# A change to a kernel

A Trainium2 kernel in raw Bass. Each change is traced through the code before it is run; then its result is given, and at the end why.

## The inputs

From the reference program:

~~~python
kernel_name = 'mk_gnn_resnorm_d4_gnn_r32_91e878'
~~~

The reference program's inputs, by name, type and shape:

~~~text
x: float32 [3125, 128]
src: int32 [53125]
dst: int32 [53125]
edge_attr_16: float32 [53125, 16]
edge_type_8: int32 [53125]
L0_gnn_node_proj_w: float32 [128, 128]
L0_gnn_node_proj_b: float32 [128]
L0_gnn_edge_W: float32 [2, 8, 128, 128]
L0_gnn_edge_b: float32 [2, 8, 128]
L0_gnn_gru_wih: float32 [2, 384, 128]
L0_gnn_gru_whh: float32 [2, 384, 128]
L0_gnn_gru_bih: float32 [2, 384]
L0_gnn_gru_bhh: float32 [2, 384]
L0_gnn_out_w: float32 [128, 128]
L0_gnn_out_b: float32 [128]
L1_gnn_W1: float32 [8, 128, 128]
L1_gnn_root1: float32 [128, 128]
L1_gnn_b1: float32 [128]
L1_gnn_W2: float32 [8, 128, 128]
L1_gnn_root2: float32 [128, 128]
L1_gnn_b2: float32 [128]
L1_gnn_W3: float32 [8, 128, 128]
L1_gnn_root3: float32 [128, 128]
L1_gnn_b3: float32 [128]
L1_gnn_res_w: float32 [128, 128]
L1_gnn_res_b: float32 [128]
L2_gnn_W: float32 [128, 128]
L2_gnn_b: float32 [128]
L3_gnn_W1: float32 [160, 128]
L3_gnn_b1: float32 [128]
L3_gnn_W2: float32 [128, 128]
L3_gnn_b2: float32 [128]
~~~

## The kernel

This version passes the check below. Parts that the changes do not touch are left out, as marked.

~~~python
from contextlib import ExitStack
import numpy as np
import concourse.bass as bass
from concourse import mybir
F32 = mybir.dt.float32
I32 = mybir.dt.int32
U8 = mybir.dt.uint8
ALU = mybir.AluOpType
ACT = mybir.ActivationFunctionType
AX = mybir.AxisListType
ds = bass.ds
P = 128
NODES = 3125
EDGES = 53125
NB = 26
NP = NB * P
TB = 25
NV = TB * P
BS = 126
NU = TB * BS
CB = 4
CH = CB * BS
NCH = -(-TB // CB)
SLOTS = 4
T = 8
A = 16
TC = T + A
G = 8
GE = G * P
NG = -(-EDGES // GE)
# ... lines 31 to 37 left out
QS = 5
NQ = TB * QS
# ... lines 40 to 43 left out
CAP = QS * SPAN
WD = 21
WT = WD * T
NW = -(-NODES // WD)
NWP = TB * (BS // WD)
PIECE = NWP // 6
PIECES = NWP // PIECE
INV_PIECES = 7
GW = 12
NTRI = -(-NW // 3)
NGRP = -(-NW // GW)
RECORD_COLS = 4 * P + 4
FAR_CODE = 32767
RECS = NQ * P
RS, DS, SS, XS, NS = 6, 4, 4, 6, 3
RANKS = TB * CAP
YW = 5
YN = YW * WD
NYB = NU // YN
YU = -(-NYB // CB)
# ... lines 64 to 71 stand in the diff
LAG = 5
# ... lines 73 to 78 stand in the diff
           + [f"edge1_{t}" for t in range(T)]
           + [f"{s}{l}_{g}" for l in range(2) for s in ("wih", "whh") for g in "rzn"] + ["out", "res"]
# ... lines 81 to 84 left out
B_NAMES = (["proj"] + [f"{s}{l}_{g}" for l in range(2) for s in ("bih", "bhh") for g in "rzn"]
           + [f"both{l}_{g}" for l in range(2) for g in "rz"]
           + ["out", "res", "b0", "b1", "b2", "gcn", "mlp1", "mlp2", "eps"])
B_AT = {n: i for i, n in enumerate(B_NAMES)}
DST_ROWS, SRC_ROWS, SB_ROWS = slice(96, 96 + TC), slice(32, 32 + A), slice(64, 64 + TB)
TYPE_ROWS, COUNT_ROWS = slice(96, 96 + T), slice(64, 96 + TC)
# ... lines 91 to 93 left out
        self.eng, self.sem, self.base, self.j = eng, sem, 0, 0
# ... lines 95 to 117 left out
def graph_kernel(nc, xT_d, dst_rows_d, dst_d, src_d, typ_d, mark_d, w_d, b_d, iota_d, out_d):
    with ExitStack() as ctx:
# ... lines 120 to 122 left out
        def q(name):
            if name not in sems:
                sems[name] = ctx.enter_context(nc.semaphore(name))
            return sems[name]
        def after(eng, name, run, count):
            eng.wait_ge(q(name), TOTALS[name] * (run - FIRST_RUN.get(name, 0)) + count)
# ... lines 129 to 134 left out
        def slot_wait(eng, name, slots, run, n, i, each=16):
            s = i % slots
            eng.wait_ge(q(f"{name}_{s}"), each * ((run - 1) * len(range(s, n, slots)) + i // slots + 1))
# ... lines 138 to 140 left out
        x1_d = nc.dram_tensor("chunks", (RECS + RS * P, RECORD_COLS), F32).ap()
# ... lines 142 to 145 left out
        inv_d = nc.dram_tensor("inverse_counts", (T, NU), F32).ap()
        inv_rows = inv_d.rearrange("t (n one) -> (t n) one", one=1)
        ps = ctx.enter_context(nc.psum_tensor("ps", [P, 8, 512], F32))
# ... lines 149 to 153 left out
        res = sb("res", [P, NV])
        acc = sb("acc", [P, NP])
# ... lines 156 to 173 left out
        with ExitStack() as loop_buffers:
            def one(name, shape, dt=F32):
                return loop_buffers.enter_context(nc.sbuf_tensor(name, shape, dt))
# ... lines 177 to 185 left out
            far_lo = one("far_lo", [P, G])
            far_w = one("far_w", [P, G])
            spaces = one("spaces", [P, 4 * NT])
            own_row = one("own_row", [P, NT])
            sent = one("sent", [P, 3, G])
            marks = one("marks", [P, 2, G, MC])
            onehot = one("onehot", [P, 2, G, P])
            lane1h = one("lane1h", [P, 2, G, P])
            sb1h = one("sb1h", [P, 2, TB * (G + 1)])
            sb_seen = one("sb_seen", [P, 2, TB * (G + 1)])
            sb_go = one("sb_go", [P, TB * (G + 1)])
            rank_prod = one("rank_prod", [P, TB * G])
# ... lines 198 to 204 stand in the diff
        with ExitStack() as slot_buffers:
            def kept(name, shape, dt=F32):
# ... lines 207 to 212 left out
            deg_part = kept("deg_part", [P, NQ])
# ... lines 214 to 222 left out
            with ExitStack() as gcn_buffers:
# ... lines 224 to 232 left out
                sums = three("sums", [P, 2, P + A])
# ... lines 234 to 256 left out
        tmp_flat = tmp[:].rearrange("p a b -> p (a b)")
        agg = [agg_rows[:, i, :].rearrange("p (t n) -> p t n", t=T) for i in range(2)]
        inv = [tmp_flat[:, i * T * GW * WD:(i + 1) * T * GW * WD].rearrange("p (t n) -> p t n", t=T) for i in range(2)]
        spare = agg_rows[:].rearrange("p a b -> p (a b)")
        rec_flat = rec[:].rearrange("p a b -> p (a b)")
        mark = rec_flat[:, 0:SUB * WIDE].rearrange("p (s c) -> p s c", s=SUB)
        dummy = shot[:].rearrange("p a b -> p (a b)")[0:1, SS * SPAN - RECORD_COLS:]
# ... lines 264 to 268 left out
        srow_u8 = lst[:, 2400:2400 + P].bitcast(U8).rearrange("p (a b) -> p a b", a=4)
        starts_here = lst[:, 3 * NWP * 4:3 * NWP * 4 + NWP]
# ... lines 271 to 277 stand in the diff
        (cell_n, seen, before_w, chunk0, chunk1, cells, starts, origin, ends) = [
            lst[0:TB, i * 160:i * 160 + NWP] for i in range(9)]
# ... lines 280 to 283 left out
        def wt(name, n=1):
            return w[:, W_AT[name]:W_AT[name] + n * P]
# ... lines 286 to 291 left out
        def chunk(buf, c):
            return buf[:, c * CH:c * CH + width(c)]
        def bank(i, c):
            return ps[:, i, 0:width(c)]
# ... lines 296 to 334 left out
        def record_got(eng, i):
            s = i % GR
            eng.wait_ge(q(f"x1_stored_{s}"), 16 * (5 * len(range(s, NQ, XS)) + 2 * (i // GR + 1)))
        def record_put(eng, v):
            s = v % XO
            eng.wait_ge(q(f"rec_got_{s}"), 16 * (5 * len(range(s, NW, RS)) + v // XO + 1))
        def odd_groups(buf):
            return buf.rearrange("p (n two c) -> p two n c", two=2, c=G)[:, 1]
        def plan(k):
            at = [(i, 0, "tile", i) for i in range(NQ)]
            for v in range(NW):
                turn = next(r for r, limit in enumerate(LIMITS) if v < limit)
                first = LIMITS[turn - 1] if turn else 0
                step = TB / (LIMITS[turn] - first)
# ... lines 349 to 355 stand in the diff
        def woven(k):
            for kind, n in plan(k):
                yield kind, n
                if kind == "sums" and n % GW == 4 and n >= GW:
                    yield "transform", n // GW - 1
            yield "transform", NGRP - 1
        def joined():
            for k in (3, 4, 5):
                body = plan(k)
                last_tile = body.index(("tile", NQ - 1))
                assert body[last_tile + 1][1] >= REUSED, body[last_tile + 1]
                early = 0
                for at, (kind, n) in enumerate(body):
# ... lines 369 to 372 left out
                    late = at - last_tile - 1
# ... lines 374 to 399 left out
        def attrs_sent(eng, k):
            eng.wait_ge(q("attr_sent"), 16 * G * (AT[k][-1] + 1))
        def marks_sent(eng, g):
            s = g % SUB
            eng.wait_ge(q(f"mark_sent_{s}"), 16 * G * (g // SUB + 1))
# ... lines 405 to 412 left out
        def _(eng):
# ... lines 414 to 420 left out
            eng.dma_start(w[:, P:W_AT["ident"]], w_d[:, P:W_AT["ident"]]).then_inc(q("loaded_rest"), 16)
            eng.dma_start(w[:, W_FIRST * P:], w_d[:, W_FIRST * P:]).then_inc(q("loaded_rest"), 16)
# ... lines 423 to 429 left out
            def lanes_load(k, s):
                eng.dma_start(srow[:, s % NS, :],
                              srow_d[s * QS * 4:(s + 1) * QS * 4, :].rearrange("c p -> (c p)").partition_broadcast(P))\
                   .then_inc(q(f"lanes_loaded_{s % NS}"), 16)
            def inv_load(gi):
                c0, c1 = grp_cols(gi)
                eng.dma_start(inv[gi % 2][:, :, 0:c1 - c0], inv_d[:, c0:c1].partition_broadcast(P))\
# ... lines 437 to 443 stand in the diff
                after(eng, "x1_evac", k, i + 1)
                cols = RECORD_COLS if k == 1 else 4 * P
                at = (n % TB * QS + n // TB) * P
                eng.dma_start(x1_d[at:at + P, 0:cols], xs[:, i % XS, 0:cols])\
                   .then_inc(q(f"x1_stored_{i % XS}"), 16)
                ahead = n // QS + NS - 1
# ... lines 450 to 452 left out
                elif n % QS == 0 and ahead < TB:
# ... lines 454 to 456 left out
                if k >= 4 and n in (27, 36):
                    after(eng, "agg_evac", k - 1, NTRI)
                    inv_load((n - 27) // 9)
                if 3 <= k < 5 and n == NQ - 1:
# ... lines 461 to 470 stand in the diff
                    lanes_load(2, s)
                after(eng, "gru_h", 0, NCH)
                attr_load(2)
            def second_layer():
                for kind, i in woven(2):
                    if kind == "tile":
                        store_tile(2, i)
                after(eng, "acc_evac", 2, NGRP)
                general(2)
# ... lines 480 to 494 left out
            def general(k):
                with bad(eng):
                    if k == GCN:
                        eng.wait_ge(q("gcn_rows"), YU)
                        for c in range(NYB):
                            eng.dma_start(gcn_table_d[c * YN:(c + 1) * YN, :], yrows[0:YN, c, :]).then_inc(q("gcn_stored"), 16)
                        eng.wait_ge(q("gcn_stored"), 16 * NYB)
                    for buf, d in ((gen_dst, dst_d), (gen_src, src_d), (gen_typ, typ_d)):
                        eng.dma_start(buf[:], d).then_inc(q("gen_loaded"), 16)
                    if k < GCN:
                        table_stores(k, gen_flat)
                    else:
                        with eng.Fori(0, NG) as g:
                            eng.wait_ge(q("gen_free"), g + (1 + (GCN - 1) * (NG + 1)))
                            eng.dma_start(gen_mark[:], mark_d[:, ds(g * (G * TC), G * TC)]).then_inc(q("gen_marks"), 16)
# ... lines 510 to 516 stand in the diff
                if g % 2 == 0 and g >= SUB:
# ... lines 518 to 523 stand in the diff
                with eng.Fori(0, NG) as g:
                    eng.wait_ge(q("far_free"), g + 1)
                    eng.dma_start(mark[:, 0, :], mark_d[:, ds(g * (G * TC), G * TC)]).then_inc(q("far_marks"), 16)
            eng.wait_ge(q("lanes_ready"), 1)
            eng.dma_start(srow_d.rearrange("(i c) p -> c i p", c=NQ), srow_u8[0:NQ]).then_inc(q("lanes_stored"), 16)
            eng.dma_start(x1_d[RECS:RECS + 1, :], dummy).then_inc(q("rows_cleared"), 16)
            eng.wait_ge(q("rows_cleared"), 32)
# ... lines 531 to 539 stand in the diff
            eng.dma_start(lists_d[1, 0:TB], origin).then_inc(q("lists_stored"), 16)
# ... lines 541 to 546 stand in the diff
            other_layers()
            eng.wait_ge(q("lanes_stored"), 32)
            def targets_load(c):
# ... lines 550 to 556 left out
            for v in range(NW - XO, NW):
# ... lines 558 to 561 left out
            for i in range(NQ):
                if i >= GR:
                    eng.wait_ge(q("gcn_sum"), i - GR + 1)
                eng.dma_start(grec[:, i % GR, 0:4 * P], x1_d[i * P:(i + 1) * P, 0:4 * P]).then_inc(q(f"x1_stored_{i % GR}"), 16)
# ... lines 566 to 570 left out
            for c in range(NCH):
                after(eng, "ln_out", 3, c + 1)
                eng.dma_start(chunk(out_d, c), chunk(x, c)).then_inc(q("out_stored"), 16)
            eng.wait_ge(q("out_stored"), 16 * NCH)
        @block.gpsimd
        def _(eng):
            def rows_of(buf, table, index, sem):
                eng.indirect_dma_start(buf, None, table, bass.IndirectOffsetOnAxis(ap=index, axis=0)).then_inc(sem, 16)
            def send_attrs(k, n):
                g = 2 * (AT[k][0] + n // G) + 1
                if n == 0:
# ... lines 582 to 588 stand in the diff
                st.did(eng.tensor_scalar(sent[:, 0, :], rank_f[:, tiles], float(CAP), 1e6, ALU.is_ge, ALU.mult))
                st.did(eng.tensor_scalar(sent[:, 1, :], src_sb[:, tiles], float(CAP), None, ALU.mult))
                st.settle()
                st.do(eng.tensor_tensor(sent[:, 1, :], sent[:, 1, :], sent[:, 0, :], ALU.add))
                st.do(eng.tensor_tensor(sent[:, 1, :], sent[:, 1, :], rank_f[:, tiles], ALU.add))
                st.did(eng.tensor_scalar(sent[:, 0, :], sent[:, 1, :], float(RANKS), None, ALU.is_ge))
# ... lines 595 to 599 left out
            def send_marks(g):
                s = g % SUB
                eng.wait_ge(q(f"mark_loaded_{s}"), 16 * (g // SUB + 1))
                for t in range(G):
                    c = g * G + t
                    eng.indirect_dma_start(attr_d, bass.IndirectOffsetOnAxis(ap=rank_to[:, c:c + 1], axis=0),
                                           mark[:, s, t * TC + T:(t + 1) * TC], None).then_inc(q(f"mark_sent_{s}"), 16)
            def general(k):
                weighted = 3 <= k < GCN
                table = gcn_table_d if k == GCN else table_rows
                with bad(eng):
                    eng.wait_ge(q("gen_idx"), k)
                    if k < GCN:
                        all_stored(eng, k)
                    with eng.Fori(0, NG) as g:
                        eng.wait_ge(q("gen_free"), g + (1 + (k - 1) * (NG + 1)))
                        eng.tensor_copy(gen_stage[:, 0, :], gen_row[:, ds(g * G, G)]).then_inc(q("gen_staged"), 1)
                        eng.tensor_copy(gen_stage[:, 1, :], gen_inv[:, ds(g * G, G)]).then_inc(q("gen_staged"), 1)
                        eng.wait_ge(q("gen_staged"), g * 2 + (2 + (k - 1) * 2 * NG))
                        eng.sem_inc(q("rows_known"), 1)
                        for t in range(G):
                            rows_of(gen_msg[:, t, :], table, gen_stage[:, 0, t:t + 1], q("gen_gathered"))
                        if weighted:
                            for t in range(G):
                                rows_of(gen_w[:, t:t + 1], inv_rows, gen_stage[:, 1, t:t + 1], q("gen_weights"))
            st = Steps(eng, q("pool_steps"))
            eng.wait_ge(q("rows_cleared"), 16)
            rows_of_ranks(0)
            for g in range(0, NG, 2):
# ... lines 629 to 645 stand in the diff
                            slot_wait(eng, "x1_stored", XS, k, NQ, i)
                    if v >= RS:
                        after(eng, "win_mm", k, v - RS + 1)
# ... lines 649 to 659 stand in the diff
                    general(k)
            after(eng, "acc_evac", 5, NGRP)
            for k in (3, 4, 5):
                general(k)
            eng.wait_ge(q("lanes_ready"), 2)
            for v in range(NW):
                after(eng, "x1_evac", 6, v + 1)
                eng.indirect_dma_start(x1_d, bass.IndirectOffsetOnAxis(ap=put_idx[:, v:v + 1], axis=0), xo[:, v % XO, :], None)\
                   .then_inc(q(f"rec_got_{v % XO}"), 16)
            general(GCN)
        @block.tensor
        def _(eng):
# ... lines 672 to 722 left out
            def general(k):
# ... lines 724 to 763 left out
            def gru(l, c):
# ... lines 765 to 768 left out
                    after(eng, "gru_cand", l, c - back + 1)
                for i, gate in enumerate("rz"):
# ... lines 771 to 783 stand in the diff
                elif k < 4 and c >= 2:
                    after(eng, "rows_kept", k, c - 1)
                for b in blocks_of(c):
                    j = b - c * CB
                    last = mm(ps[0:BS, ROW_BANKS[k][c % 2], j * P:(j + 1) * P], block_of(feed(k), b), wt("ident"),
                              start=True, stop=True, is_transpose=True)
                last.then_inc(q("rows_mm"), 1)
            def spread_slots(k, i):
# ... lines 792 to 798 stand in the diff
                    after(eng, "x1_evac", k, i - 2)
                elif k >= 4:
                    after(eng, "x1_evac", k - 1, NQ)
                after(eng, "shot", k, i + 1)
                for j in range(4):
                    last = mm(ps[:, STAGE1_BANKS[i % 3], j * P:(j + 1) * P], shot[0:BS, i % SS, j * P:(j + 1) * P],
                              hrow[0:BS, sb_, :], start=True, stop=True)
                last.then_inc(q("stage1_mm"), 1)
            def transform(k, gi):
                c0, c1 = grp_cols(gi)
                out = ps[:, 6 + gi % 2, 0:c1 - c0]
                after(eng, "agg_evac", k, min(4 * (gi + 1), NTRI))
                if gi >= 2:
                    after(eng, "acc_evac", k, gi - 1)
                elif k >= 4:
                    after(eng, "acc_evac", k - 1, NGRP)
                for t in range(T):
                    last = mm(out, wt(REL[k], T)[:, t * P:(t + 1) * P], agg[gi % 2][:, t, 0:c1 - c0], start=t == 0,
                              stop=k <= 2 and t == T - 1)
                if k >= 3:
                    last = mm(out, wt(f"root{k - 3}"), feed(k)[:, c0:c1], start=False, stop=True)
                last.then_inc(q("xf_mm"), 1)
            def sum_window(k, v):
                i = v // 3
                if v % 3 == 0 and i >= 2:
                    after(eng, "agg_evac", k, i - 1)
                elif v % 3 == 0 and k >= 4:
                    after(eng, "agg_evac", k - 1, NTRI)
                after(eng, "dhot", k, v + 1)
                slot_wait(eng, "rec_got", RS, k, NW, v)
                for j in range(4):
                    last = mm(ps[:, 4 + i % 2, (v % 3) * WT:(v % 3 + 1) * WT], rec[:, v % RS, j * P:(j + 1) * P],
# ... lines 831 to 844 stand in the diff
                for kind, n in woven(2):
                    if kind == "tile":
                        spread_slots(2, n)
                    elif kind == "sums":
                        sum_window(2, n)
                    else:
                        transform(2, n)
                after(eng, "acc_evac", 2, NGRP)
                general(2)
            def other_layers():
                for kind, k, n in joined():
# ... lines 856 to 867 left out
            def ln_center(r, c, bank_no):
                if c >= 2:
                    after(eng, "ln_kept", r, c - 1)
                mm(bank(bank_no, c), wt("center"), chunk(acc, c), start=True, stop=True).then_inc(q("ln_center"), 1)
# ... lines 872 to 877 left out
            def ln_spread(r, c, bank_no):
# ... lines 879 to 881 left out
                for b in blocks_of(c):
                    last = mm(in_chunk(ps[:, bank_no, :], c, b), stat[0:BS, 1, b:b + 1].to_broadcast([BS, P]),
# ... lines 884 to 888 left out
            for i in range(NCH):
                if i >= 2:
                    after(eng, "h_ready", 0, i - 1)
# ... lines 892 to 904 stand in the diff
            for j in range(4):
                last = mm(ps[0:NQ, 7, j * P:(j + 1) * P], src1[:, j * NQ:(j + 1) * NQ], wt("ident"), start=True, stop=True)
# ... lines 907 to 911 left out
            for i in range(NCH + 1):
                if i < NCH:
                    gru(0, i)
                if i >= 1:
# ... lines 916 to 922 stand in the diff
                    gru(1, i)
                if 1 <= i < NCH + 1:
# ... lines 925 to 928 left out
                    mm(bank(3, c), wt("out"), chunk(h, c), start=True, stop=True)\
# ... lines 930 to 947 left out
            for c in range(NCH):
                if c >= 2:
                    eng.wait_ge(q("res_used"), c - 1)
                mm(bank(6 + c % 2, c), wt("res"), chunk(x, c), start=True, stop=True).then_inc(q("res_mm"), 1)
# ... lines 952 to 1070 left out
        def _(eng):
# ... lines 1072 to 1081 left out
            def first_loop():
# ... lines 1083 to 1085 left out
                for g in range(NG):
# ... lines 1087 to 1099 left out
                    act(big[:, g % 2, :], away, ACT.Relu, scale=-1.0, bias=wt("ones")[:, 0:1])\
                        .then_inc(q("tile_ready"), 1)
            def keep_rows(k, c):
                after(eng, "rows_mm", k, c + 1)
# ... lines 1104 to 1109 stand in the diff
                    if i >= XS:
                        slot_wait(eng, "x1_stored", XS, k, NQ, i - XS)
                    elif k >= 4:
                        slot_wait(eng, "x1_stored", XS, k - 1, NQ, range(i, NQ, XS)[-1])
                    if k == 1:
                        act(xs[:, i % XS, 4 * P:RECORD_COLS], code[:, 4 * i:4 * i + 4], ACT.Copy)
                    act(xs[:, i % XS, 0:4 * P], ps[:, STAGE1_BANKS[i % 3], :], ACT.Copy).then_inc(q("x1_evac"), 1)
                def keep_sums(k, gi):
                    after(eng, "xf_mm", k, gi + 1)
                    c0, c1 = grp_cols(gi)
                    out, got = acc[:, c0:c1], ps[:, 6 + gi % 2, 0:c1 - c0]
                    if k <= 2:
                        act(out, got, ACT.Copy).then_inc(q("acc_evac"), 1)
                    else:
                        act(out, got, ACT.Identity, bias=bs(f"b{k - 3}")).then_inc(q("acc_evac"), 1)
                def keep_three(k, i):
                    gi = i // 4
                    if i % 4 == 0 and gi >= 2:
# ... lines 1128 to 1158 stand in the diff
                            keep_tile(j, n)
                        elif kind == "transform":
                            keep_sums(j, n)
                        elif kind == "turn":
# ... lines 1163 to 1167 left out
            def ln_square(r, c, bank_no):
# ... lines 1169 to 1171 left out
                act(tmp[:, c % 2, 0:width(c)], bank(bank_no, c), ACT.Square).then_inc(q("ln_sq"), 1)
# ... lines 1173 to 1175 left out
            def gru(l, i):
                if i < NCH:
# ... lines 1178 to 1180 left out
                    act(tmp[:, 2 + i % 2, 0:width(i)], bank(gate_banks(l, i)[0], i), ACT.Sigmoid, bias=bs(f"both{l}_r"))
                    act(tmp[:, 4 + i % 2, 0:width(i)], bank(gate_banks(l, i)[1], i), ACT.Sigmoid, bias=bs(f"both{l}_z"))\
                        .then_inc(q("gru_rz"), 1)
                    after(eng, "gru_cand", l, i + 1)
                    act(tmp[:, 6, 0:width(i)], tmp[:, 6, 0:width(i)], ACT.Tanh, bias=bs(f"bih{l}_n"))\
                        .then_inc(q("gru_n"), 1)
                    after(eng, "gru_mixed", l, i + 1)
                    act(chunk(h, i), tmp[:, 7, 0:width(i)], ACT.Relu).then_inc(q("gru_h"), 1)
            eng.wait_ge(q("loaded_x"), 3 * 16)
# ... lines 1190 to 1202 stand in the diff
                    keep_rows(2, i - 1)
            layer(2)
            attrs_sent(eng, 2)
# ... lines 1206 to 1218 left out
            for u in range(YU):
                n, m = len(y_unit(u)), nodes_of(y_unit(u)[-1])
                eng.wait_ge(q("gcn_mm"), u + 1)
                if m < BS:
# ... lines 1223 to 1225 left out
                    act(yrows[0:m, u * CB + n - 1, :], ps[0:m, 4 + u % 2, (n - 1) * P:n * P], ACT.Copy).then_inc(q("gcn_rows"), 1)
# ... lines 1227 to 1229 left out
            for v in range(NW):
# ... lines 1231 to 1233 left out
                act(xo[:, v % XO, 0:4 * P].rearrange("p (m s a) -> p s m a", s=4, a=A),
                    ps[:, STAGE1_BANKS[v % 3], :].rearrange("p (s m a) -> p s m a", s=4, a=A), ACT.Copy).then_inc(q("x1_evac"), 1)
            for c in range(NCH):
                eng.wait_ge(q("turn_mm"), min(c * CB + CB, TB))
                act(chunk(nodes, c)[SRC_ROWS], ps[SRC_ROWS, 3 + c % 2, 0:width(c)], ACT.Copy).then_inc(q("turn_used"), 1)
# ... lines 1239 to 1253 left out
        def _(eng):
# ... lines 1255 to 1312 left out
            def windows():
# ... lines 1314 to 1330 left out
                vec.tensor_scalar(far_flag[:], ps[:, 7, 0:1], 1.0, None, ALU.min).then_inc(q("far_known"), 1)
# ... lines 1332 to 1403 left out
            def far():
                eng.wait_ge(q("far_known"), 1)
# ... lines 1406 to 1429 left out
            def general(k):
                weighted = 3 <= k < GCN
                with bad(eng):
# ... lines 1433 to 1443 left out
                    else:
# ... lines 1445 to 1449 left out
                        for c in range(NCH):
                            eng.wait_ge(q("spread_mm"), 2 * NCH + c + 1)
                            vec.tensor_copy(chunk(h, c)[SRC_ROWS], bank(4 + c % 2, c)[SRC_ROWS]).then_inc(q("spread_used"), 1)
# ... lines 1453 to 1521 left out
            def slots():
# ... lines 1523 to 1541 left out
                vec.tensor_tensor(code[:], code[:], none_f, ALU.add).then_inc(q("code_ready"), 1)
# ... lines 1543 to 1589 left out
            def judge():
# ... lines 1591 to 1601 left out
                vec.tensor_copy(bad_flag[:], bad_f[:]).then_inc(q("bad_known"), 1)
                st.settle()
            def list_piece(i):
# ... lines 1605 to 1611 left out
                st.do(vec.scalar_tensor_tensor(out=idx_f, in0=in_cell[:, TB, :], scalar=float(RECS), in1=idx_f, op0=ALU.mult,
                                               op1=ALU.add))
                st.do(vec.tensor_scalar(idx_f, idx_f, lane_no[:], bad_code[:], ALU.add, ALU.add))
                st.do(vec.tensor_scalar(idx_f, idx_f, float(RECS), None, ALU.min))
# ... lines 1616 to 1622 stand in the diff
                st.do(vec.memset(dcode[:, NW:, :], 200000.0))
                codes = dcode[:].rearrange("p (c i) j -> p i c j", i=YW)
# ... lines 1625 to 1654 left out
            def keep_targets():
                eng.wait_ge(q("lanes_mm"), 2)
                for a in range(5):
# ... lines 1658 to 1665 stand in the diff
                    s_ = n // QS
                    if n % QS == 0:
                        slot_wait(eng, "lanes_loaded", NS, k, TB, s_)
                    if i >= SS:
                        after(eng, "stage1_mm", k, i - SS + 1)
                    elif k >= 4:
                        after(eng, "stage1_mm", k - 1, NQ)
                    if k >= 3:
                        st.settle()
                    vec.tensor_scalar(shot[0:BS, i % SS, :], srow[0:BS, s_ % NS, (n % QS) * SPAN:(n % QS + 1) * SPAN],
                                      lane_no1[0:BS], None, ALU.is_equal).then_inc(q("shot"), 1)
                    if k == (3 if s_ < 8 else 4 if s_ < 16 else 5):
                        after(eng, "shot", k, i + 1)
                        st.did(vec.tensor_reduce(deg_part[0:BS, n:n + 1], shot[0:BS, i % SS, :], AX.X, ALU.add))
                    if k == 1 and i in beside:
                        what, args = beside[i]
                        what(*args)
                def type_hot(k, v):
                    if k == 3 and v == 0:
                        eng.wait_ge(q("lanes_stored"), 32)
                    if k == 1:
                        slot_wait(eng, "rec_got", RS, k, NW, v)
                        st.do(vec.tensor_scalar(dcode[:, v, :], rec[:, v % RS, 4 * P:RECORD_COLS], bad_code[:],
                                                float(WT * v), ALU.add, ALU.subtract))
                    if v >= DS:
                        after(eng, "win_mm", k, v - DS + 1)
                    elif k >= 4:
                        after(eng, "win_mm", k - 1, NW)
                    for j in range(4):
                        last = vec.tensor_scalar(dhot[:, v % DS, j * WT:(j + 1) * WT], iota[:, 0:WT], dcode[:, v, j:j + 1],
                                                 None, ALU.is_equal)
                    last.then_inc(q("dhot"), 1)
                    if k >= 3 and v % 3 == 2 and v >= 5:
                        scale_sums(k, v // 3 - 1)
                def update(k, c):
# ... lines 1701 to 1722 stand in the diff
                        slot_hot(j, n)
                    elif kind == "sums":
                        type_hot(j, n)
                        if n == NW - 1:
                            for i in range((NW - 3) // 3, NTRI):
                                scale_sums(j, i)
                    elif kind == "update":
                        update(j, n)
                after(eng, "acc_evac", 5, NGRP)
                for j in (3, 4, 5):
                    general(j)
            def scale_sums(k, i):
                gi = i // 4
                if i % 4 == 0:
                    slot_wait(eng, "inv_loaded", 2, k - 2, NGRP, gi)
# ... lines 1738 to 1755 left out
            def keep_state(l):
                for c in range(NCH):
                    after(eng, "state_mm", l, c + 1)
                    vec.tensor_copy(chunk(res, c), bank(4 + c % 2, c)).then_inc(q("state_kept"), 1)
            def gru(l, i):
# ... lines 1761 to 1767 left out
                vec.tensor_tensor(cand, cand, bank(gate_banks(l, i)[2], i), ALU.add).then_inc(q("gru_cand"), 1)
# ... lines 1769 to 1775 left out
            def ln_keep(r, c, bank_no):
                after(eng, "ln_sq", r, c + 1)
                vec.tensor_copy(chunk(acc, c), bank(bank_no, c)).then_inc(q("ln_kept"), 1)
# ... lines 1779 to 1781 left out
            def ln_apply(r, c, bank_no):
                after(eng, "ln_spread", r, c + 1)
                vec.tensor_tensor(chunk(x, c), chunk(acc, c), bank(bank_no, c), ALU.mult).then_inc(q("ln_out"), 1)
# ... lines 1785 to 1823 left out
                vec.tensor_scalar(chunk(res, c), bank(6 + c % 2, c), bs("res"), None, ALU.add)\
# ... lines 1825 to 1827 left out
            for i in range(NCH + 1):
                if i < NCH:
                    st.do(vec.scalar_tensor_tensor(out=chunk(h, i), in0=chunk(acc, i), scalar=0.0, in1=chunk(res, i),
                                                   op0=ALU.max, op1=ALU.add))
                    vec.tensor_tensor(chunk(acc, i), chunk(h, i), chunk(x, i), ALU.add).then_inc(q("ln_in"), 1)
                if i >= 1:
                    ln_keep(1, i - 1, (i - 1) % 2)
            for c in range(NCH):
                eng.wait_ge(q("spread_mm"), c + 1)
                vec.tensor_copy(chunk(res, c), bank(4 + c % 2, c)).then_inc(q("spread_used"), 1)
# ... lines 1838 to 1840 left out
            for i in range(NCH):
                ln_apply(1, i, 6 + i % 2)
                after(eng, "ln_out", 1, i + 1)
                vec.tensor_tensor(chunk(h, i), chunk(x, i), chunk(res, i), ALU.mult).then_inc(q("x_scaled"), 1)
# ... lines 1845 to 1853 left out
            def slot_hots(i):
                if i >= GH:
                    eng.wait_ge(q("gcn_sum"), i - GH + 1)
                for j in range(4):
                    at = tile_slots(i) + j
                    last = vec.tensor_scalar(ghot[:, i % GH, j, :], iota[:, 0:BS], gcn_lo[:, at:at + 1], None, ALU.is_equal)
                last.then_inc(q("ghot"), 1)
            def keep_block(b):
                eng.wait_ge(q("gcn_sum"), (b + 1) * QS)
# ... lines 1863 to 1970 left out
def kernel(**inputs):
# ... lines 1972 to 1975 left out
    args = [nc.dram_tensor(f"in_{n}", a.shape, mybir.dt.from_np(a.dtype), kind="ExternalInput").ap()
            for n, a in arrays.items()]
    args.append(nc.dram_tensor("out_0", (P, NV), F32, kind="ExternalOutput").ap())
# ... lines 1979 to 1981 left out
~~~

## The check

Each version is built for the chip and then run in the instruction-level simulator with its race detector on. The run must end, and the outputs must be finite and agree with the reference within bounds. A version can fail by a data race, a semaphore race, a deadlock, NaN or inf, wrong values, a read of memory that it has not written, or a refusal by the build. The simulator fills memory that was never written with NaN and refuses most reads of bytes that still belong to an earlier tile.

## Change 1, to the kernel above

~~~diff
--- before.py
+++ after.py
@@ -64,8 +64,7 @@
 XO, GR, GH = RS, XS, 3
 DST_AT, MEAN_AT = 20, 40
 LATE_GROUPS = NG // 2
-AT = {1: range(0, 16), 2: range(16, LATE_GROUPS)}
-AT_FIRST = {1: 16, 2: 6}
+AT = {1: range(0, LATE_GROUPS // 2), 2: range(LATE_GROUPS // 2, LATE_GROUPS)}
 RANK_STEPS = 9
 WIDE = G * TC
 LIMITS = (24, 57, 95, 131, NW)
@@ -73,6 +72,8 @@
 EARLY = 20
 JOINED = tuple(range(EARLY)) + (25, 26, 27, 20, 21, 28, 22, 23, 29, 24) + tuple(range(30, NQ))
 REUSED = 120
+CLEARS = 50
+LISTED, INVERTED, STATES = 22, 56, range(64, 106, 6)
 ROUND_0 = JOINED.index(24) + 1
 assert NODES * T < FAR_CODE and YN * NYB == NU and NWP == YW * NYB and BS == YN + WD
 W_NAMES = (["proj"] + [f"edge0_{t}" for t in range(T)] + ["ident", "ones", "before"]
@@ -198,7 +199,7 @@
             rank_f = one("rank_f", [P, NT])
             lane_row = one("lane_row", [P, 1])
             rank_hi = one("rank_hi", [P, G])
-            no_rows = one("no_rows", [P, RANKS // P])
+            no_rows = one("no_rows", [P, RECORD_COLS])
             rank_i = one("rank_i", [P, 4, G], I32)
             slot_lane = one("slot_lane", [P, SUB, G])
             slot_col = one("slot_col", [P, SUB, G])
@@ -271,7 +272,6 @@
         pay_i, src1_i, code_i = [spare[:, i * 512:i * 512 + NTILE].bitcast(I32) for i in range(3)]
         none_f = spare[:, 3 * 512:3 * 512 + NTILE]
         pos_all = spare[:, 0:(TB + 1) * NWP].rearrange("p (s v) -> p s v", v=NWP)
-        attrs = {1: rec_flat, 2: tmp_flat}
         org_all = tmp_flat[:, 0:TB * NWP].rearrange("p (s v) -> p s v", v=NWP)
         in_cell = lst[:, 0:(TB + 1) * PIECE].rearrange("p (s v) -> p s v", v=PIECE)
         idx_f = lst[:, (TB + 1) * PIECE:(TB + 1) * PIECE + PIECE]
@@ -349,7 +349,7 @@
                 when = (turn + 1) * TB + LAG + (v // 3 * 3 + 2 - first) * step
                 if k >= 4 and turn == 0:
                     when = 36 + (v // 3 * 3 + 2) * 19 / LIMITS[0]
-                at.append((NQ + v if k == 1 else when, 1, "sums", v))
+                at.append((when, 1, "sums", v))
             return [(kind, n) for _, _, kind, n in sorted(at)]
         def tile_no(k, i):
             return JOINED[i] if k >= 4 else i
@@ -437,7 +437,7 @@
                    .then_inc(q(f"inv_loaded_{gi % 2}"), 16)
             def attr_load(k):
                 late = mark_d.rearrange("p (n two c) -> p two n c", two=2, c=WIDE)[:, 1, AT[k][0]:AT[k][-1] + 1]
-                eng.dma_start(attrs[k][:, 0:len(AT[k]) * WIDE].rearrange("p (n c) -> p n c", c=WIDE), late)\
+                eng.dma_start(tmp_flat[:, 0:len(AT[k]) * WIDE].rearrange("p (n c) -> p n c", c=WIDE), late)\
                    .then_inc(q("attr_loaded"), 16)
             def store_tile(k, i):
                 n = tile_no(k, i)
@@ -461,10 +461,16 @@
                     for s in range(NS - 1):
                         lanes_load(k + 1, s)
             def first_layer():
-                for i in range(NQ):
+                for kind, i in woven(1):
+                    if kind != "tile":
+                        continue
                     store_tile(1, i)
-                eng.wait_ge(q("inv_ready"), INV_PIECES)
-                eng.dma_start(inv_d, acc[TYPE_ROWS, 0:NU]).then_inc(q("inv_stored"), 16)
+                    if i == LISTED:
+                        eng.wait_ge(q("idx_ready"), PIECES)
+                        attr_load(1)
+                    if i == INVERTED:
+                        eng.wait_ge(q("inv_ready"), INV_PIECES)
+                        eng.dma_start(inv_d, res[TYPE_ROWS, 0:NU]).then_inc(q("inv_stored"), 16)
                 after(eng, "acc_evac", 1, NGRP)
                 general(1)
                 for s in range(NS - 1):
@@ -510,7 +516,7 @@
                     eng.wait_ge(q("gen_done"), k)
             eng.wait_ge(q("zeros"), 1)
             eng.dma_start(attr_d[0:RANKS, :].rearrange("n d -> (n d)").rearrange("(p c r) -> p c r", p=P, c=A),
-                          no_rows[:].unsqueeze(1).to_broadcast([P, A, RANKS // P]))\
+                          no_rows[:, 0:RANKS // P].unsqueeze(1).to_broadcast([P, A, RANKS // P]))\
                .then_inc(q("rows_cleared"), 16)
             for g in range(NG):
                 eng.wait_ge(q("attr_kept"), g + 1)
@@ -518,6 +524,11 @@
                     marks_sent(eng, g - SUB)
                 eng.dma_start(mark[:, g % SUB, :], mark_d[:, ds(g * (G * TC), G * TC)])\
                    .then_inc(q(f"mark_loaded_{g % SUB}"), 16)
+                if g < CLEARS:
+                    n = RECS // CLEARS
+                    eng.dma_start(x1_d[g * n:(g + 1) * n, :].rearrange("(p r) c -> p r c", r=5),
+                                  no_rows[0:n // 5].unsqueeze(1).to_broadcast([n // 5, 5, RECORD_COLS]))\
+                       .then_inc(q("records_cleared"), 16)
             eng.wait_ge(q("far_known"), 1)
             with eng.If(eng.value_load(far_flag[0:1, 0:1], min_val=0, max_val=1) > 0):
                 marks_sent(eng, NG - SUB)
@@ -531,9 +542,6 @@
             eng.wait_ge(q("lanes_stored"), 16)
             for s in range(NS - 1):
                 lanes_load(1, s)
-            for g in (NG - 4, NG - 2):
-                marks_sent(eng, g)
-            attr_load(1)
             eng.wait_ge(q("lists_ready"), 1)
             eng.dma_start(lists_d[0, 0:TB], starts).then_inc(q("lists_stored"), 16)
             eng.dma_start(lists_d[0, TB:TB + 1], lst[TB - 1:TB, 8 * 160:8 * 160 + NWP]).then_inc(q("lists_stored"), 16)
@@ -541,6 +549,7 @@
             eng.wait_ge(q("lists_stored"), 48)
             eng.dma_start(pos_all, lists_d[0].partition_broadcast(P)).then_inc(q("lists_loaded"), 16)
             eng.dma_start(org_all, lists_d[1, 0:TB].partition_broadcast(P)).then_inc(q("lists_loaded"), 16)
+            eng.wait_ge(q("records_cleared"), 16 * CLEARS)
             first_layer()
             second_layer()
             eng.wait_ge(q("inv_stored"), 16)
@@ -582,7 +591,7 @@
                     eng.wait_ge(q("attr_loaded"), 16 * k)
                 at = n // G * WIDE + n % G * TC
                 eng.indirect_dma_start(attr_d, bass.IndirectOffsetOnAxis(ap=rank_to[:, g * G + n % G:g * G + n % G + 1], axis=0),
-                                       attrs[k][:, at + T:at + TC], None).then_inc(q("attr_sent"), 16)
+                                       tmp_flat[:, at + T:at + TC], None).then_inc(q("attr_sent"), 16)
             def rows_of_ranks(g):
                 tiles = slice(g * G, (g + 1) * G)
                 eng.wait_ge(q("slot_known"), g + 1)
@@ -629,17 +638,12 @@
                 if g + 2 < NG:
                     rows_of_ranks(g + 2)
                 send_marks(g)
-            eng.wait_ge(q("code_ready"), 1)
-            for n in range(G * len(AT[1])):
-                send_attrs(1, n)
-            attrs_sent(eng, 1)
             eng.wait_ge(q("idx_ready"), PIECES)
+            for g in (NG - 4, NG - 2):
+                marks_sent(eng, g)
             for k in range(1, 6):
                 for v in range(NW):
-                    if k == 1 and v == 0:
-                        for i in range(NQ - XS, NQ):
-                            slot_wait(eng, "x1_stored", XS, k, NQ, i)
-                    if k >= 2 and v in (0,) + LIMITS:
+                    if v in (0,) + LIMITS:
                         done = TB * (((0,) + LIMITS).index(v) + 1)
                         done = ROUND_0 if k >= 4 and v == 0 else done
                         for i in range(done - XS, done):
@@ -649,11 +653,10 @@
                     elif k >= 4:
                         after(eng, "win_mm", k - 1, NW)
                     rows_of(rec[:, v % RS, :], x1_d[0:RECS + 1, :], idx[:, v:v + 1], q(f"rec_got_{v % RS}"))
-                    if k == 2 and v == 0:
-                        for n in range(AT_FIRST[2]):
-                            send_attrs(2, n)
-                    if k == 2 and v % 2 == 1 and AT_FIRST[2] + v // 2 < G * len(AT[2]):
-                        send_attrs(2, AT_FIRST[2] + v // 2)
+                    if k <= 2:
+                        n = G * len(AT[k])
+                        for i in range(v * n // NW, (v + 1) * n // NW):
+                            send_attrs(k, i)
                 if k <= 2:
                     after(eng, "acc_evac", k, NGRP)
                     eng.wait_ge(q("bad_known"), 1)
@@ -771,13 +774,16 @@
                     mm(bank(banks[i], c), wt(f"wih{l}_{gate}"), chunk(acc, c), start=True, stop=False)
                     mm(bank(banks[i], c), wt(f"whh{l}_{gate}"), chunk(h, c), start=False, stop=True)
                 mm(bank(banks[2], c), wt(f"wih{l}_n"), chunk(acc, c), start=True, stop=True).then_inc(q("gru_mm"), 1)
-            def candidate_state(l):
+            def first_state(c):
+                if c >= 1:
+                    after(eng, "state_kept", 0, c)
+                mm(bank(3, c), wt("whh0_n"), chunk(h, c), start=True, stop=True).then_inc(q("state_mm"), 1)
+            def second_state():
                 for c in range(NCH):
                     if c >= 2:
-                        after(eng, "state_kept", l, c - 1)
-                    mm(bank(4 + c % 2, c), wt(f"whh{l}_n"), chunk(h, c), start=True, stop=True)\
-                        .then_inc(q("state_mm"), 1)
-                after(eng, "state_kept", l, NCH)
+                        after(eng, "state_kept", 1, c - 1)
+                    mm(bank(4 + c % 2, c), wt("whh1_n"), chunk(h, c), start=True, stop=True).then_inc(q("state_mm"), 1)
+                after(eng, "state_kept", 1, NCH)
             def turn_rows(k, c):
                 if k >= 4 and c >= 1:
                     after(eng, "rows_kept", k, c)
@@ -792,7 +798,7 @@
                 sb_ = tile_no(k, i) % TB
                 if tile_no(k, i) < TB and sb_ % CB == 0:
                     after(eng, "rows_kept", k, sb_ // CB + 1)
-                if k == 1 and i == 11 * QS:
+                if k == 1 and i == 3:
                     eng.wait_ge(q("flags_known"), 1)
                     mm(ps[:, 6, 256:262], wt("ones"), flags[:], start=True, stop=True).then_inc(q("flags_mm"), 1)
                 if i >= 3:
@@ -831,14 +837,17 @@
                               dhot[:, v % DS, j * WT:(j + 1) * WT], start=j == 0, stop=j == 3)
                 last.then_inc(q("win_mm"), 1)
             def first_layer():
-                for i in range(NQ):
-                    spread_slots(1, i)
-                for v in range(NW):
-                    sum_window(1, v)
-                    if v % GW == 4 and v >= GW:
-                        transform(1, v // GW - 1)
-                transform(1, NGRP - 1)
+                for kind, n in woven(1):
+                    if kind == "tile":
+                        if n in STATES:
+                            first_state(STATES.index(n))
+                        spread_slots(1, n)
+                    elif kind == "sums":
+                        sum_window(1, n)
+                    else:
+                        transform(1, n)
                 after(eng, "acc_evac", 1, NGRP)
+                after(eng, "state_kept", 0, NCH)
                 eng.wait_ge(q("bad_known"), 1)
                 general(1)
             def second_layer():
@@ -892,13 +901,12 @@
                 mm(bank(4 + i % 2, i), wt("proj"), chunk(x, i), start=True, stop=True).then_inc(q("proj_mm"), 1)
             eng.wait_ge(q("far_lanes"), 1)
             mm(ps[:, 7, 0:1], wt("ones"), flags[:, 0:1], start=True, stop=True).then_inc(q("far_lanes_mm"), 1)
-            eng.wait_ge(q("loaded_rest"), 2 * 16)
+            eng.wait_ge(q("far_known"), 1)
             after(eng, "h_ready", 0, NCH)
-            candidate_state(0)
-            eng.wait_ge(q("far_known"), 1)
             first_loop()
             far()
             eng.wait_ge(q("loop_done"), 1)
+            eng.wait_ge(q("loaded_rest"), 2 * 16)
             for c in range(NCH):
                 turn_rows(1, c)
             eng.wait_ge(q("src1_ready"), 1)
@@ -916,7 +924,7 @@
                     after(eng, "gru_h", 0, i)
                     turn_rows(2, i - 1)
             after(eng, "gru_cand", 0, NCH)
-            candidate_state(1)
+            second_state()
             second_layer()
             for i in range(NCH + 3):
                 if i < NCH:
@@ -1104,6 +1112,11 @@
                 n = len(blocks_of(c))
                 act(hrow[0:BS, c * CB:c * CB + n, :].rearrange("p a b -> p (a b)"), ps[0:BS, ROW_BANKS[k][c % 2], 0:n * P],
                     ACT.Copy).then_inc(q("rows_kept"), 1)
+            def first_state(c):
+                if c == 0:
+                    eng.wait_ge(q("inv_stored"), 16)
+                after(eng, "state_mm", 0, c + 1)
+                act(chunk(res, c), bank(3, c), ACT.Copy).then_inc(q("state_kept"), 1)
             def layer(k):
                 def keep_tile(k, i):
                     after(eng, "stage1_mm", k, i + 1)
@@ -1128,31 +1141,23 @@
                         after(eng, "xf_mm", k, gi - 1)
                     after(eng, "win_mm", k, tri_of(i)[-1] + 1)
                     act(agg_part(agg, i), tri_view(i), ACT.Copy).then_inc(q("agg_evac"), 1)
-                if k == 1:
-                    eng.wait_ge(q("code_ready"), 1)
-                    for i in range(NQ):
-                        keep_tile(1, i)
-                    eng.wait_ge(q("inv_stored"), 16)
-                    for i in range(NTRI):
-                        keep_three(1, i)
-                        if i % 4 == 1 and i >= 5:
-                            keep_sums(1, i // 4 - 1)
-                    keep_sums(1, NGRP - 2 if NTRI % 4 == 1 else NGRP - 1)
-                    if NTRI % 4 == 1:
-                        keep_sums(1, NGRP - 1)
-                    eng.wait_ge(q("bad_known"), 1)
-                elif k == 2:
-                    for kind, n in woven(2):
+                if k <= 2:
+                    if k == 1:
+                        eng.wait_ge(q("code_ready"), 1)
+                    for kind, n in woven(k):
                         if kind == "tile":
-                            keep_tile(2, n)
+                            keep_tile(k, n)
+                            if k == 1 and n in STATES:
+                                first_state(STATES.index(n))
                         elif kind == "transform":
-                            keep_sums(2, n)
+                            keep_sums(k, n)
                         else:
                             if n % 3 == 2 and n >= 5:
-                                keep_three(2, n // 3 - 1)
+                                keep_three(k, n // 3 - 1)
                             if n == NW - 1:
                                 for i in range((NW - 3) // 3, NTRI):
-                                    keep_three(2, i)
+                                    keep_three(k, i)
+                    eng.wait_ge(q("bad_known"), 1)
                 else:
                     for kind, j, n in joined():
                         if kind == "tile":
@@ -1190,13 +1195,11 @@
             for i in range(NCH):
                 eng.wait_ge(q("proj_mm"), i + 1)
                 act(chunk(h, i), bank(4 + i % 2, i), ACT.Relu, bias=bs("proj")).then_inc(q("h_ready"), 1)
-            for c in range(NCH):
-                after(eng, "state_mm", 0, c + 1)
-                act(chunk(res, c), bank(4 + c % 2, c), ACT.Copy).then_inc(q("state_kept"), 1)
             first_loop()
             for c in range(NCH):
                 keep_rows(1, c)
             layer(1)
+            attrs_sent(eng, 1)
             for i in range(NCH + 1):
                 gru(0, i)
                 if i >= 1:
@@ -1616,7 +1619,7 @@
                 vec.tensor_scalar(idx[:, cols], idx_f, 0.0, None, ALU.max).then_inc(q("idx_ready"), 1)
             def invert_counts(a):
                 n = NU // INV_PIECES
-                rows_ = acc[TYPE_ROWS, a * n:(a + 1) * n]
+                rows_ = res[TYPE_ROWS, a * n:(a + 1) * n]
                 st.do(vec.tensor_scalar(rows_, nodes[TYPE_ROWS, a * n:(a + 1) * n], 1.0, None, ALU.max))
                 vec.reciprocal(rows_, rows_).then_inc(q("inv_ready"), 1)
             def target_codes():
@@ -1658,8 +1661,8 @@
                     last = vec.tensor_copy(trow_u8[0:NWP * 4 // 5, a, :], ps[0:NWP * 4 // 5, 7 if a < 4 else 3, a % 4 * P:(a % 4 + 1) * P])
                 last.then_inc(q("lanes_ready"), 1)
             def layer(k):
-                beside = {1: [(20 + 4 * a, invert_counts, a) for a in range(INV_PIECES)] + [(60, judge)]
-                             + [(66 + 4 * a, list_piece, a) for a in range(PIECES)]}.get(k, [])
+                beside = {1: [(5, judge)] + [(8 + 2 * a, list_piece, a) for a in range(PIECES)]
+                             + [(26 + 4 * a, invert_counts, a) for a in range(INV_PIECES)]}.get(k, [])
                 beside = {at: (what, args) for at, what, *args in beside}
                 def slot_hot(k, i):
                     n = tile_no(k, i)
@@ -1701,22 +1704,14 @@
                     after(eng, "acc_evac", k - 1, min(2 * c + 2, NGRP))
                     vec.scalar_tensor_tensor(out=chunk(h, c), in0=chunk(acc, c), scalar=0.0, in1=chunk(res, c),
                                              op0=ALU.max, op1=ALU.add).then_inc(q("h_ready"), 1)
-                if k == 1:
-                    for i in range(NQ):
-                        slot_hot(1, i)
-                    for v in range(NW):
-                        type_hot(1, v)
-                    after(eng, "acc_evac", 1, NGRP)
-                    general(1)
-                    return
-                if k == 2:
-                    for kind, n in woven(2):
+                if k <= 2:
+                    for kind, n in woven(k):
                         if kind == "tile":
-                            slot_hot(2, n)
+                            slot_hot(k, n)
                         elif kind == "sums":
-                            type_hot(2, n)
-                    after(eng, "acc_evac", 2, NGRP)
-                    general(2)
+                            type_hot(k, n)
+                    after(eng, "acc_evac", k, NGRP)
+                    general(k)
                     return
                 for kind, j, n in joined():
                     if kind == "tile":
~~~

### Trace

1. Hunks in order.
 - `AT` becomes 0..12 and 13..25; `AT_FIRST` goes.
 - `CLEARS`, `LISTED`, `INVERTED` and `STATES` are new.
 - `no_rows` becomes [P, 516].
 - `attrs` is dropped; both attribute loads use `tmp_flat`.
 - `plan(1)` interleaves sums with tiles.
 - Sync: `first_layer` is woven, with `attr_load(1)` after tile 22 and the `inv_d` store after tile 56, from `res`. 50 clears of `x1_d` are added on `records_cleared`. The `marks_sent` waits leave.
 - Pool: the `code_ready` wait and the bulk sends leave. `marks_sent` comes after `idx_ready`. k=1 gathers wait per round, and sends are spread over windows.
 - PE: `first_state` uses bank 3, the flags matmul moves to i=3, and the `loaded_rest` wait moves.
 - ACT: `first_state` writes `res`, the layer is woven, and `attrs_sent(eng, 1)` is added.
 - Vector: `invert_counts` writes `res`, `judge` and `list_piece` are earlier in `beside`, and the layer is woven.

2. Constants. NQ=125, NW=ceil(3125/21)=149, NTRI=50, NGRP=13, NG=52, NCH=7, LATE_GROUPS=26. `STATES` = 64,70,76,82,88,94,100, seven values, equal to NCH. NWP=150, PIECE=25, PIECES=6. RECS=16000, so n=320 per clear, 64 partitions times 5 rows of 516. 50 clears cover 0..15999 exactly, and row 16000 stays with `dummy`.

3. Is the clear ordered against stores and gathers? Sync waits `records_cleared` at 16*50 before `first_layer()`, which issues every store into `x1_d`. Pool gathers wait on `x1_stored`, which those stores raise. The DRAM side is closed. The wait is for the full total, so sharing one semaphore is sound.

4. Who writes `no_rows`? Its fill is in left-out lines and is announced by `zeros`, which sync waits on first. Whether that fill covers all 516 columns is not printed. Growth is small.

5. Is `no_rows` reused while the clears read it? It lives in `loop_buffers`, whose space `slot_buffers` may take. The last clear is issued at g=49, and sync waits for them only before `first_layer`. ACT writes `hrow` in `keep_rows(1,c)`, and Vector writes its first shots, without waiting on `records_cleared`. If such a buffer lies on the bytes of `no_rows`, no wait on `records_cleared` orders the write after the DMA read. The deciding allocations are left out (lines 177 to 185, 207 to 256). This stays a risk with no demonstrated overlap.

6. `mark` lies in `rec_flat`, which gathers overwrite. Pool does `marks_sent` for 48 and 50 after `idx_ready`. If marks alternate as before, those are the last even groups, and their totals cover every send. Vector's loop and `far` precede `idx_ready` in its order. Dropping `code_ready` is covered, since `idx_ready` comes later on Vector.

7. `attr_load(1)` writes `tmp_flat[:, 0:13*192]`, columns 0..2495, where `org_all` uses 3750. Sync waits `idx_ready` at 6, raised by the final op of each `list_piece`, at Vector slots 8,10..18. Sync reaches this wait after tile 22, so Vector is not held back by it. ACT's GRU writes `tmp` slices 2 to 5 after `attrs_sent(eng, 1)`, 16*8*13=1664. Vector's printed candidate slice is 6, from column 3072, outside the range.

8. Sends. k=1 has 104. v=0 gives range(0,0), v=1 gives range(0,1), v=74 gives range(51,52), and v=148 gives range(103,104). All are sent once. n=0 waits `attr_loaded` 16. k=2 has 104 and reaches 3328, matching AT[2][-1]+1=26. `attr_load(2)` waits `gru_h` 7, which ACT reaches after 1664, so no second-layer increment can meet the first wait.

9. Interleaving and deadlock. The k=1 window 0 comes at position 30 or later. Pool's v=0 waits for the stores of tiles 19..24. These need sync past tile 22, whose wait was met at Vector slot 18. At `INVERTED`, sync waits `inv_ready` 7. Pieces run at Vector slots 26,30..50, all before tile 56. ACT at tile 64 waits `inv_stored`, issued after store 56. No cycle appears. The round boundaries equal those already used at k=2.

10. `first_state`. PE issues c=0 before tile 64 into bank 3, and ACT evacuates it after keeping tile 64. PE's c=1, before tile 70, waits `state_kept` 1. The last is at 100, and PE waits `state_kept` 7 before `general(1)` and the GRU. Bank 3 is apart from the window banks 4 and 5 and the transform banks 6 and 7. Stage-1 banks are left out. The same-engine order on ACT puts `inv_stored` before the first overwrite of `res`. `h` is not rewritten until the GRU.

11. The flags matmul at i=3 writes bank 6 before the `x1_evac` wait of that tile. Could ACT still be reading row chunk 6? By `turn_rows`, only `rows_kept` 5 is sure. The Trainium skill's PSUM page says a PE write and another engine's read in one bank and quadrant collide even at other columns. The values of `ROW_BANKS[1]` are left out. The printed source matmul into bank 7 follows the same turn loop with only `src1_ready`, which suggests the pair is elsewhere, but does not prove it. `transform(1,0)` reuses bank 6 only after `agg_evac` 4, which follows `dhot`, hence after `judge` at slot 5.

12. `agg` shares bytes with `pos_all`. The first `keep_three` needs `win_mm` 3, hence `dhot` 3, which Vector issues after slot 18. Closed. `inv_rows` users start at k=3, and sync waits `inv_stored` before `other_layers`.

13. The `loaded_rest` wait moves behind the loop. `wt("ones")` was already read before it, and `whh0_n` is now read at tile 64, after it. In `type_hot`, k=1 reads code columns from `rec` after its `rec_got` wait. Columns 512..515 are written by the k=1 stores or the `dummy` store, or are cleared zeros.

14. Weighing. Every printed wait chain closes with matching totals. The riskiest access is the clear DMA reading `no_rows` from a scoped buffer. On the DRAM side it is closed by `eng.wait_ge(q("records_cleared"), 16 * CLEARS)`, while the SBUF side is left open here. Next is bank 6 at i=3. Either would be a data race. Without a shown overlap, the forecast is a narrow pass.

Verdict before the run: it passes the check (chance of passing: 57 in 100).

### Result

The version passed the check.

## Why change 1 passed

A near version failed with a data race:

~~~text
PsumBankConflict: PSUM bank conflict (core 0): PE WRITE(ps) and the earlier Activation READ(ps) both use PSUM bank 4, partitions 0-31, and nothing orders them: the earlier instruction is Activation instruction #7 and engine PE is only synchronized with Activation instructions through #5.
Prior Instruction I-22665 : ACT Activation wait:S[proj_mm]>=7 out=[dt.float32@h_set+3024:[[3200, 128], [1, 126]]] in=[dt.float32@ps_set+2048:[[4096, 128], [1, 126]], dt.float32@bias_set:[[26, 128], [1, 1]], 1, 0] func=ActivationFunctionType.Relu  update:S[h_ready]++1
[cut]
~~~

From that version to this one (the hunks that bear on the fault; 5 others are left out):

~~~diff
--- before.py
+++ after.py
@@ -896,9 +903,9 @@
             mm(ps[:, 7, 0:1], wt("ones"), flags[:, 0:1], start=True, stop=True).then_inc(q("far_lanes_mm"), 1)
             eng.wait_ge(q("far_known"), 1)
+            after(eng, "h_ready", 0, NCH)
             first_loop()
             far()
             eng.wait_ge(q("loop_done"), 1)
             eng.wait_ge(q("loaded_rest"), 2 * 16)
-            after(eng, "h_ready", 0, NCH)
             for c in range(NCH):
                 turn_rows(1, c)
~~~

Removing `candidate_state(0)` from the PE stream also removes its `state_kept` waits. These stood between the projection and `first_loop()`, and the last one asked for all seven chunks. What still keeps PE off banks 4 and 5 is `after(eng, "h_ready", 0, NCH)`, which stays before `first_loop()`.

The projection loop is not enough by itself. At its last trip, i=6, PE waits only for `h_ready` 5, then writes bank 4 + 6%2 = 4. ACT's seventh Relu reads that bank after `proj_mm` 7.

The near version placed the `h_ready` wait after `loop_done`. Its message matches: a PE write and Activation instruction #7 share bank 4, with PE synchronized only through #5. The printed prior instruction waits for `proj_mm` 7 and raises `h_ready`. The PE write is not named in the message and `first_loop` is left out, so it is likely the writer.

The deciding rule is the message's, and the Trainium skill's PSUM page agrees: two engines on one bank and quadrant must be ordered, even at different columns. In the passing kernel before the change, the same wait stood before `candidate_state(0)` and protected the loop too.

Five other hunks also differ between the two versions and are not printed. The message names nothing beyond the PSUM conflict, and no run with only the wait restored is shown.

On a chip. No chip run of this version is shown, and a pass in the simulator leaves that open.

The trace in hindsight. The forecast was right. One statement is false as written: step 3 says that `first_layer()` issues every store into `x1_d`. The `dummy` row is stored before it, and the later layers and Pool's scatters store after it. The conclusion stands, because the `dummy` store goes to row `RECS`, which no clear touches, and the later stores follow the same wait or depend on work behind it. The decisive place was never examined: steps 1 and 13 treat only the `loaded_rest` wait in that hunk, and neither lists the waits that left with `candidate_state(0)` nor tests `h_ready` 7 against 5.

Step 14 rests the pass on `records_cleared`, which closes the DRAM order but not this PSUM hazard. Steps 4, 5 and 11 rest on left-out lines. "column 3072" in step 7 assumes an unprinted width of `tmp`.

The pass settles, for the simulator, that no race arises from reuse of `no_rows` or from bank 6 at i=3. It does not show which unprinted line or placement prevents them.

To carry over. When a block of matmuls is moved out from between two phases that may reuse PSUM banks, list the waits that leave with it and check that the producer still waits for the last evacuation, not just the one its two-bank rotation needed.
